# Deeper x-tile prefetch and statistics lookahead in batch 0's start phase, with first-group QKV released per column chunk

A Trainium2 kernel in raw Bass, reviewed for correctness before it was run.

## The reference

~~~python
import numpy as np
import jax
import jax.numpy as jnp
def _softmax(x, axis=-1):
    return jax.nn.softmax(x, axis=axis)
def _gelu(x):
    return jax.nn.gelu(x, approximate=True)
def _silu(x):
    return jax.nn.silu(x)
def _sigmoid(x):
    return jax.nn.sigmoid(x)
def _layernorm(x, axis=-1, eps=1e-05):
    m = jnp.mean(x, axis=axis, keepdims=True)
    v = jnp.var(x, axis=axis, keepdims=True)
    return (x - m) / jnp.sqrt(v + eps)
def _scatter_add(tgt, idx, src, axis=0):
    return tgt.at[idx].add(src)
def _segment_sum(src, seg, n):
    return jax.ops.segment_sum(src, seg, n)
kernel_name = 'mk_adaln_d1_jaxref_r2_6effe8'
def setup_inputs(seed: int=0):
    np.random.seed(seed)
    _w = jnp.asarray
    def _L0_attn_setup():
        import jax, jax.numpy as jnp
        import numpy as np
        B, T, C, H = (2, 1024, 512, 16)
        HS = C // H
        def _rope_cos_sin(t, hs):
            pos = jnp.arange(t, dtype=jnp.float32)[:, None]
            i = jnp.arange(1, hs // 2 + 1, dtype=jnp.float32)[None]
            theta = 1.0 / 10000.0 ** (2.0 * (i - 1.0) / hs)
            ang = pos * theta
            return (jnp.cos(ang), jnp.sin(ang))
        def _apply_rope(u, cos, sin):
            u2 = u.reshape(*u.shape[:-1], HS // 2, 2)
            x0, x1 = (u2[..., 0], u2[..., 1])
            c = cos[None, None]
            s = sin[None, None]
            r0 = x0 * c - x1 * s
            r1 = x0 * s + x1 * c
            return jnp.stack([r0, r1], axis=-1).reshape(u.shape)
        key = jax.random.key(seed)
        ks = jax.random.split(key, 5)
        return {'x': jax.random.normal(ks[0], (B, T, C), dtype=jnp.float32), 'W_qkv': jax.random.normal(ks[1], (C, 3 * C), dtype=jnp.float32) * 0.02, 'b_qkv': jax.random.normal(ks[2], (3 * C,), dtype=jnp.float32) * 0.02, 'W_proj': jax.random.normal(ks[3], (C, C), dtype=jnp.float32) * 0.02, 'b_proj': jax.random.normal(ks[4], (C,), dtype=jnp.float32) * 0.02}
    _L0_attn_in = _L0_attn_setup()
    def _L0_ffn_setup():
        import jax, jax.numpy as jnp
        import numpy as np
        S, B, D, H, DH = (2048, 8, 512, 16, 64)
        def _forward(x, Wg, Wq, bq, Wkv, bkv, Wo, bo, ln_g, ln_b):
            s_len, bsz, d_model = x.shape
            n_head, _, d_head = Wq.shape
            cap = s_len // n_head
            scale = 1.0 / d_head ** 0.5
            h = jnp.transpose(x, (1, 0, 2))
            t = h
            probs = jax.nn.softmax(h @ Wg, axis=-1)
            scores = jnp.transpose(probs, (0, 2, 1))
            _, idx = jax.lax.top_k(scores, cap)
            idx = jnp.sort(idx, axis=-1)
            hg = jnp.take_along_axis(h[:, None, :, :], idx[..., None], axis=2)
            hg = jnp.transpose(hg, (1, 0, 2, 3))
            q = jnp.einsum('hbcd,hde->hbce', hg, Wq) + bq[:, None, None, :]
            kv = jnp.einsum('hbcd,hde->hbce', hg, Wkv) + bkv[:, None, None, :]
            k, v = jnp.split(kv, 2, axis=-1)
            att = jnp.einsum('hbid,hbjd->hbij', q, k) * scale
            p = jax.nn.softmax(att, axis=1)
            av = jnp.einsum('hbij,hbjd->hbid', p, v)
            ao = jnp.einsum('hbid,hde->hbie', av, Wo) + bo
            tok = jnp.transpose(idx, (1, 0, 2))
            b_ids = jnp.arange(bsz)[None, :, None]
            outs = jnp.zeros_like(t).at[b_ids, tok].add(ao)
            y = t + outs
            mu = jnp.mean(y, axis=-1, keepdims=True)
            var = jnp.var(y, axis=-1, keepdims=True)
            yn = (y - mu) * jax.lax.rsqrt(var + 1e-05) * ln_g + ln_b
            return jnp.transpose(yn, (1, 0, 2))
        key = jax.random.key(seed)
        ks = jax.random.split(key, 6)
        s = 0.02
        return {'x': jax.random.normal(ks[0], (S, B, D), jnp.float32), 'attn_mask': jnp.zeros((S, S), jnp.bool_), 'Wg': jax.random.normal(ks[1], (D, H), jnp.float32) * s, 'Wq': jax.random.normal(ks[2], (H, D, DH), jnp.float32) * s, 'bq': jnp.zeros((H, DH), jnp.float32), 'Wkv': jax.random.normal(ks[3], (H, D, 2 * DH), jnp.float32) * s, 'bkv': jnp.zeros((H, 2 * DH), jnp.float32), 'Wo': jax.random.normal(ks[4], (H, DH, D), jnp.float32) * s, 'bo': jnp.zeros((D,), jnp.float32), 'ln_g': jnp.ones((D,), jnp.float32), 'ln_b': jnp.zeros((D,), jnp.float32)}
    _L0_ffn_in = _L0_ffn_setup()
    _L0_c = _w((lambda *s: np.random.randn(*s).astype(np.float32) * 0.05)(4, 512))
    _L0_wmod = _w((lambda *s: np.random.randn(*s).astype(np.float32) * 0.05)(512, 6 * 512) * 512 ** (-0.5))
    _d = {'L0_attn_x': _L0_attn_in['x'], 'L0_attn_W_qkv': _L0_attn_in['W_qkv'], 'L0_attn_b_qkv': _L0_attn_in['b_qkv'], 'L0_attn_W_proj': _L0_attn_in['W_proj'], 'L0_attn_b_proj': _L0_attn_in['b_proj'], 'L0_ffn_attn_mask': _L0_ffn_in['attn_mask'], 'L0_ffn_Wg': _L0_ffn_in['Wg'], 'L0_ffn_Wq': _L0_ffn_in['Wq'], 'L0_ffn_bq': _L0_ffn_in['bq'], 'L0_ffn_Wkv': _L0_ffn_in['Wkv'], 'L0_ffn_bkv': _L0_ffn_in['bkv'], 'L0_ffn_Wo': _L0_ffn_in['Wo'], 'L0_ffn_bo': _L0_ffn_in['bo'], 'L0_ffn_ln_g': _L0_ffn_in['ln_g'], 'L0_ffn_ln_b': _L0_ffn_in['ln_b'], 'L0_c': _L0_c, 'L0_wmod': _L0_wmod}
    _x0 = _d['L0_attn_x']
    _d['L0_attn_x'] = jax.random.normal(jax.random.fold_in(jax.random.key(seed), 1), (4, 2048, 512), dtype=_x0.dtype)
    del _x0
    return _d
def reference(L0_attn_x, L0_attn_W_qkv, L0_attn_b_qkv, L0_attn_W_proj, L0_attn_b_proj, L0_ffn_attn_mask, L0_ffn_Wg, L0_ffn_Wq, L0_ffn_bq, L0_ffn_Wkv, L0_ffn_bkv, L0_ffn_Wo, L0_ffn_bo, L0_ffn_ln_g, L0_ffn_ln_b, L0_c, L0_wmod):
    def _L0_attn_ref(x, W_qkv, b_qkv, W_proj, b_proj):
        import jax, jax.numpy as jnp
        import numpy as np
        B, T, C, H = (2, 1024, 512, 16)
        HS = C // H
        def _rope_cos_sin(t, hs):
            pos = jnp.arange(t, dtype=jnp.float32)[:, None]
            i = jnp.arange(1, hs // 2 + 1, dtype=jnp.float32)[None]
            theta = 1.0 / 10000.0 ** (2.0 * (i - 1.0) / hs)
            ang = pos * theta
            return (jnp.cos(ang), jnp.sin(ang))
        def _apply_rope(u, cos, sin):
            u2 = u.reshape(*u.shape[:-1], HS // 2, 2)
            x0, x1 = (u2[..., 0], u2[..., 1])
            c = cos[None, None]
            s = sin[None, None]
            r0 = x0 * c - x1 * s
            r1 = x0 * s + x1 * c
            return jnp.stack([r0, r1], axis=-1).reshape(u.shape)
        b, t, c = x.shape
        qkv = x @ W_qkv + b_qkv
        qkv = qkv.reshape(b, t, H, 3 * HS).transpose(0, 2, 1, 3)
        q, k, v = jnp.split(qkv, 3, axis=-1)
        cos, sin = _rope_cos_sin(t, HS)
        q = _apply_rope(q, cos, sin)
        k = _apply_rope(k, cos, sin)
        att = jnp.einsum('bhqd,bhkd->bhqk', q, k) / jnp.sqrt(jnp.float32(HS))
        causal = jnp.tril(jnp.ones((t, t), dtype=bool))[None, None]
        att = jnp.where(causal, att, jnp.float32(-1000000000.0))
        att = jax.nn.softmax(att, axis=-1)
        y = jnp.einsum('bhqk,bhkd->bhqd', att, v)
        y = y.transpose(0, 2, 1, 3).reshape(b, t, c)
        return y @ W_proj + b_proj
    def _L0_ffn_ref(x, attn_mask, Wg, Wq, bq, Wkv, bkv, Wo, bo, ln_g, ln_b):
        import jax, jax.numpy as jnp
        import numpy as np
        S, B, D, H, DH = (2048, 8, 512, 16, 64)
        def _forward(x, Wg, Wq, bq, Wkv, bkv, Wo, bo, ln_g, ln_b):
            s_len, bsz, d_model = x.shape
            n_head, _, d_head = Wq.shape
            cap = s_len // n_head
            scale = 1.0 / d_head ** 0.5
            h = jnp.transpose(x, (1, 0, 2))
            t = h
            probs = jax.nn.softmax(h @ Wg, axis=-1)
            scores = jnp.transpose(probs, (0, 2, 1))
            _, idx = jax.lax.top_k(scores, cap)
            idx = jnp.sort(idx, axis=-1)
            hg = jnp.take_along_axis(h[:, None, :, :], idx[..., None], axis=2)
            hg = jnp.transpose(hg, (1, 0, 2, 3))
            q = jnp.einsum('hbcd,hde->hbce', hg, Wq) + bq[:, None, None, :]
            kv = jnp.einsum('hbcd,hde->hbce', hg, Wkv) + bkv[:, None, None, :]
            k, v = jnp.split(kv, 2, axis=-1)
            att = jnp.einsum('hbid,hbjd->hbij', q, k) * scale
            p = jax.nn.softmax(att, axis=1)
            av = jnp.einsum('hbij,hbjd->hbid', p, v)
            ao = jnp.einsum('hbid,hde->hbie', av, Wo) + bo
            tok = jnp.transpose(idx, (1, 0, 2))
            b_ids = jnp.arange(bsz)[None, :, None]
            outs = jnp.zeros_like(t).at[b_ids, tok].add(ao)
            y = t + outs
            mu = jnp.mean(y, axis=-1, keepdims=True)
            var = jnp.var(y, axis=-1, keepdims=True)
            yn = (y - mu) * jax.lax.rsqrt(var + 1e-05) * ln_g + ln_b
            return jnp.transpose(yn, (1, 0, 2))
        return _forward(x, Wg, Wq, bq, Wkv, bkv, Wo, bo, ln_g, ln_b)
    x = L0_attn_x
    mod = (_silu(L0_c) @ L0_wmod).reshape(L0_c.shape[0], 6, 1, -1)
    sa, ca, ga, sb, cb, gb = (mod[:, 0], mod[:, 1], mod[:, 2], mod[:, 3], mod[:, 4], mod[:, 5])
    ga = (2 * (ga >= 0) - 1) * jnp.maximum(jnp.abs(ga), 0.25)
    gb = (2 * (gb >= 0) - 1) * jnp.maximum(jnp.abs(gb), 0.25)
    h = _layernorm(x, axis=-1) * (1 + ca) + sa
    x = x + ga * _L0_attn_ref(h, L0_attn_W_qkv, L0_attn_b_qkv, L0_attn_W_proj, L0_attn_b_proj)
    h = _layernorm(x, axis=-1) * (1 + cb) + sb
    x = x + gb * _L0_ffn_ref(h, L0_ffn_attn_mask, L0_ffn_Wg, L0_ffn_Wq, L0_ffn_bq, L0_ffn_Wkv, L0_ffn_bkv, L0_ffn_Wo, L0_ffn_bo, L0_ffn_ln_g, L0_ffn_ln_b)
    return x
_drawn_inputs = setup_inputs
def setup_inputs(seed=0):
    import zlib
    import numpy as np
    out = dict(_drawn_inputs(seed))
    spreads = {'L0_ffn_bq': (0.0, 0.1),
     'L0_ffn_bkv': (0.0, 0.1),
     'L0_ffn_bo': (0.0, 0.1),
     'L0_ffn_ln_g': (1.0, 0.6),
     'L0_ffn_ln_b': (0.0, 0.996)}
    factors = {'L0_attn_W_qkv': 8.0,
     'L0_attn_b_qkv': 8.0,
     'L0_attn_W_proj': 8.0,
     'L0_attn_b_proj': 35.051}
    for name, (base, spread) in spreads.items():
        noise = np.random.default_rng([zlib.crc32(name.encode()), seed]).standard_normal(out[name].shape)
        drawn = base * np.exp(spread * noise) if base else spread * noise
        out[name] = jnp.asarray(drawn.astype(out[name].dtype))
    for name, factor in factors.items():
        out[name] = (out[name] * factor).astype(out[name].dtype)
    return out
~~~

## The kernel before

This version passed the check below.

Parts that the change does not touch are left out, as marked.

~~~python
from contextlib import ExitStack
import concourse.bass as bass
from concourse import mybir
ALU = mybir.AluOpType
ACT = mybir.ActivationFunctionType
AX = mybir.AxisListType
F32 = mybir.dt.float32
F16 = mybir.dt.float16
BF16 = mybir.dt.bfloat16
P = 128
EPS = 1e-5
W_SCALE = 64.0
M_SCALE = 256.0
MASKED = -1e30
def wait_value(count):
    return max(count, 0) if isinstance(count, int) else count
def adaln_block_kernel(nc, x, w_qkv, b_qkv, w_proj, b_proj, ln_g, ln_b, c, w_mod, b_cols, rope, out):
    B, T, C = x.shape
    N_QKV = w_qkv.shape[1]
    HS = 32
    H = C // HS
    HG = P // HS
    NG = H // HG
    KC = C // P
    NT = T // P
    QC = 512
    TPC = QC // P
    NC_ = T // QC
    GW = HG * 3 * HS
    R = 3 * HS
    RM = R + 2
    SCALE = float(HS) ** -0.5
    STEPS = [(cq, kt) for cq in range(NC_) for kt in range(TPC * (cq + 1))]
    UNITS = [(qt, kc) for qt in range(NT) for kc in range(qt // TPC + 1)]
    NS = len(STEPS)
    assert len(UNITS) == NS
    PAIRS = [s for s, (cq, kt) in enumerate(STEPS) if kt < TPC * cq and kt % 2 == 0]
    NP = len(PAIRS)
    LEAVE = {cq: max(i for i, (q, _) in enumerate(STEPS) if q == cq) + 1 for cq in range(NC_ - 1)}
    LEAVE[NC_ - 1] = -1
    FAST = {"leave": 0, 0: 1, 1: 1, 2: 2, 3: 2, "norm": 2, "high": 3, "low": 4, "store": 5}
    LATE = {0: 2, 1: 2, 2: 3, 3: 3, "norm": 3, "high": 4, "low": 4, "store": 5}
    SLOW = {"leave": 0, 0: 1, 1: 2, 2: 3, 3: 4, "norm": 4, "high": 5, "low": 6, "store": 7}
# ... lines 44 to 50 left out
    HEAD_AT = {6 + 2 * k: k for k in range(NT)}
    OWN_AT = {start + 2 * k: TPC * cq + k for cq, start in enumerate((12, 20, 31)) for k in range(TPC)}
    FIRST_TAIL = 2
# ... lines 54 to 92 left out
    ot_d = nc.dram_tensor("attn_out_T", (B, P, NG, 2, T), F16, kind="Internal").ap()
    mod_d = nc.dram_tensor("modulation", (B, 8, C), F32, kind="Internal").ap()
    w16_d = nc.dram_tensor("w_qkv_halves", (P, 2, KC, N_QKV), F16, kind="Internal").ap()
    with ExitStack() as ctx:
        def sb(name, shape, dt):
            return ctx.enter_context(nc.sbuf_tensor(name, shape, dt))
        def sem(name):
            return ctx.enter_context(nc.semaphore(name))
# ... lines 101 to 133 left out
        colmod = sb("colmod", [P, 2, KC], F32)
        stats = sb("stats", [P, 2, 6], F32)
        mv = sb("mv", [P, 2, 2], F32)
        mv2 = sb("mv2", [P, 2, 2], F32)
        rstd = sb("rstd", [P, 2, 1], F32)
        rstd2 = sb("rstd2", [P, 2, 1], F32)
        vare = sb("vare", [P, 2, 1], F32)
        shift = sb("shift", [P, 2, 1], F32)
        neg_half = sb("neg_half", [P, 1], F32)
        neg_one = sb("neg_one", [P, 1], F32)
# ... lines 144 to 148 left out
        NB2 = 2 * HG * T
        stage_wmod = [qk_words[:, 0:2 * KC * C].rearrange("p (k n) -> p k n", k=KC),
                      qk_words[:, NB2 // 2:NB2 // 2 + 4 * KC * C].rearrange("p (k n) -> p k n", k=KC)]
        stage_w16 = prob[:].rearrange("p a b h q -> p (a b h q)").bitcast(F16).rearrange(
            "p (a k n) -> p a k n", a=2, k=KC)
        first_rows = qk_words[0:B, 2 * KC * C:(2 * KC + 2) * C].rearrange("p (m n) -> p m n", n=C)
        late_rows = prob[:].rearrange("p a b h q -> p (a b h q)")[0:B, 0:6 * C].rearrange("p (m n) -> p m n", n=C)
        prow = bc[0:B, 0:5, :]
        end_x = psum2[:].rearrange("p a h q -> p (a h) q")
        end_wk, end_x1 = (prob[:].rearrange("p a b h q -> p (a b h) q")[:, TPC * i:TPC * (i + 1), :] for i in range(2))
        spare_half = prob[:, 2].rearrange("p b h q -> p (b h q)").bitcast(F16)[:, 0:4 * QC].rearrange(
            "p (k a q) -> p k a q", k=2, a=2)
        def halves(c):
            return spare_half if c % 2 == 0 else half
        def tail_buffers(b, t):
            if isinstance(b, int) and b == B - 1 and t >= NT - TPC:
                i = t - (NT - TPC)
                return end_x[:, i, :], end_wk[:, i, :], end_x1[:, i, :]
            return xs[:, t % 2, :], wk[:, t % 2, :], x1[:, t % 2, :]
        NBK = 3
        ps_scores = [ctx.enter_context(nc.psum_tensor(f"ps_scores{i}", [P, QC], F32)) for i in range(NBK)]
        ps_out = ctx.enter_context(nc.psum_tensor("ps_out", [P, QC], F32))
        ps_den = ctx.enter_context(nc.psum_tensor("ps_den", [P, QC], F32))
        ring = [ctx.enter_context(nc.psum_tensor(f"ring{i}", [P, QC], F32)) for i in range(NBK)]
        mod_banks = ps_scores[0:2] + [ps_out, ps_den, ps_out, ps_den]
        c_ld, w_ld, wp_ld, wm_ld, row_ld, rope_ld = (sem(n) for n in ("c_ld", "w_ld", "wp_ld", "wm_ld", "row_ld", "rope_ld"))
        late_wm_ld = [sem(f"late_wm_ld{i}") for i in range(2)]
        start_x_ld = [sem(f"start_x_ld{i}") for i in range(TPC)]
        w_hi, wqkv_split, wproj_split, w_st = (sem(n) for n in ("w_hi", "wqkv_split", "wproj_split", "w_st"))
        consts, silu_e, silu_done, mod_mm, mod_read, mod_row, mod_st, scale_rows = (
            sem(n) for n in ("consts", "silu_e", "silu_done", "mod_mm", "mod_read", "mod_row", "mod_st", "scale_rows"))
        turn_free = sem("turn_free")
        col_ld, bc_ld, ot_dma = (sem(n) for n in ("col_ld", "bc_ld", "ot_dma"))
        x_ld, ot_ld, out_dma = ([sem(f"{n}{i}") for i in range(2)] for n in ("x_ld", "ot_ld", "out_dma"))
        wg_ld = sem("wg_ld")
        head_stat, head_rstd, head_norm, head_scaled, head_hi, head_done = (
            sem(n) for n in ("head_stat", "head_rstd", "head_norm", "head_scaled", "head_hi", "head_done"))
        qk_mm, v_mm, x_evac, v_evac, turned, hi_done, lo_done = (
            sem(n) for n in ("qk_mm", "v_mm", "x_evac", "v_evac", "turned", "hi_done", "lo_done"))
        turn_ld = [sem(f"turn_ld{i}") for i in range(2)]
        stack_dma = [[sem(f"stack_dma{i}_{j}") for j in range(2)] for i in range(2)]
        ring_full, ring_free = sem("ring_full"), sem("ring_free")
        max_split, max_turned, max_rows, max_dma = (
            sem(n) for n in ("max_split", "max_turned", "max_rows", "max_dma"))
        scores_done, exp_done, prob_used, pair_sum, pair_used = (
            sem(n) for n in ("scores_done", "exp_done", "prob_used", "pair_sum", "pair_used"))
        sums_left, recip_done, out_normed, out_hi, out_split, end_split = (
            sem(n) for n in ("sums_left", "recip_done", "out_normed", "out_hi", "out_split", "end_split"))
        tail_x_bias, tail_x1_sum, tail_stats1, tail_rstd1, tail_x1_shift, tail_stats2, tail_rstd2, tail_done = (
            sem(n) for n in ("tail_x_bias", "tail_x1_sum", "tail_stats1", "tail_rstd1", "tail_x1_shift",
                             "tail_stats2", "tail_rstd2", "tail_done"))
        def job_base(b):
            return 0 if b == 0 else NT * b - NT // 2
        freed_by = ["act"] * NT + ["dve"] * (NS * HG)
        for b in range(B):
# ... lines 204 to 217 left out
        def job(G, c, kind):
            return 2 * (NC_ * G + c) + kind
        def batches(body):
            n = NS * HG + NT
            for b in range(B):
                n = body(b, b == 0, b == B - 1, n)
            return n
        block = ctx.enter_context(nc.Block())
        @block.sync
        def _(sp):
            def load_x(b, t, to=None):
                if not isinstance(b, int):
                    sp.wait_ge(mod_st, 32)
                sp.dma_start(xs[:, t % 2, :] if to is None else to, x[b, t * P:(t + 1) * P, :]).then_inc(x_ld[t % 2], 16)
            def load_columns(b):
                with nc.allow_non_contiguous_dma(reason="a batch's columns of the modulation, 1024 words"):
# ... lines 234 to 237 left out
                    "p a k n -> p (a k) n")).then_inc(wg_ld, 16)
                sp.dma_start(bv[:], b_qkv[g * GW + 2 * P:(g + 1) * GW].rearrange("(a n) -> a n", a=1).to_broadcast(
                    [P, P])).then_inc(wg_ld, 16)
            with nc.allow_non_contiguous_dma(reason="c transposed, 2048 words"):
                for k in range(KC):
                    sp.dma_start(cT[:, k, :], c[:, k * P:(k + 1) * P].rearrange("b p -> p b")).then_inc(c_ld, 16)
            sp.dma_start(stage_wqkv, w_qkv.rearrange("(k p) n -> p k n", p=P)).then_inc(w_ld, 16)
            sp.dma_start(stage_wmod[0], w_mod.rearrange("(k p) n -> p k n", p=P)[:, :, 0:2 * C]).then_inc(wm_ld, 16)
            def start_x(t):
                sp.dma_start(end_x[:, t % TPC, :], x[0, t * P:(t + 1) * P, :]).then_inc(start_x_ld[t % TPC], 16)
            for t in range(2):
                start_x(t)
            sp.dma_start(bqk[:], b_cols).then_inc(rope_ld, 16)
            sp.dma_start(stage_wproj, w_proj.rearrange("(k p) n -> p k n", p=P)).then_inc(wp_ld, 16)
            for t in range(2, TPC):
                start_x(t)
            sp.wait_ge(wqkv_split, 1)
            sp.dma_start(w16_d, stage_w16).then_inc(w_st, 16)
            sp.wait_ge(mod_row, 1)
            sp.dma_start(mod_d[:, 0:2, :], first_rows).then_inc(mod_st, 16)
            sp.wait_ge(mod_st, 16)
            load_columns(0)
            sp.wait_ge(w_st, 16)
            load_group(0)
            for i in range(TPC):
                sp.wait_ge(head_norm, i + 1)
                start_x(TPC + i)
                if i % 2 == 1:
                    part = i // 2
                    sp.dma_start(stage_wmod[1][:, :, 2 * part * C:2 * (part + 1) * C], w_mod.rearrange(
                        "(k p) n -> p k n", p=P)[:, :, 2 * (part + 1) * C:2 * (part + 2) * C]).then_inc(late_wm_ld[part], 16)
            for i, row in enumerate((b_proj, ln_g, ln_b)):
                sp.dma_start(prow[:, i, :], row.rearrange("(a n) -> a n", a=1).to_broadcast([B, C])).then_inc(row_ld, 16)
            def load_turn(S):
                if S >= 2:
                    sp.wait_ge(turned, 2 * (S - 1))
                c = S % NC_
                sp.dma_start(turn[:, S % 2], rope[:, :, c * QC:(c + 1) * QC]).then_inc(turn_ld[S % 2], 16)
            def stack_halves(G, c, kind):
                j = job(G, c, kind)
                sp.wait_ge(lo_done, j + 1)
                for r, a in enumerate((0, 0, 1) if kind == 0 else (0, 1, 0)):
                    sp.dma_start(qk[r * HS:(r + 1) * HS, G % 2, kind, :, c * QC:(c + 1) * QC],
                                 halves(c)[:, kind, a, :]).then_inc(stack_dma[kind][c % 2], 16)
            def qkv(G, before, row_load, tail_load):
                for c in range(NC_):
                    if c > 0:
                        stack_halves(G, c - 1, 1)
                    if G < NG * B - 1 or c < NC_ - 1:
                        load_turn(NC_ * G + c + 1)
                    if c == 0 and before is not None:
                        maxima_rows(before, before % 2)
                    if c == 0:
                        row_load()
# ... lines 292 to 305 left out
            def tail_loads(b, t, xs_use, count):
                Z = NT * b + t
# ... lines 308 to 325 left out
            def body(b, first, last, n):
                for g in range(NG):
# ... lines 328 to 331 left out
                    def tail_load(at):
                        if at in tail:
                            t = tail[at]
                            Z = NT * (b - 1) + t
# ... lines 336 to 346 left out
                    for s in range(NS):
                        cq = leaving(s, "store", bool(own))
                        if cq == NC_ - 1 and g == 0 and not first:
                            store_ot(b - 1, NG - 1, cq)
                        elif cq is not None and not (cq == NC_ - 1 and g == 0):
                            store_ot(b, g - (cq == NC_ - 1), cq)
                        if s + 2 != FIRST_TAIL:
# ... lines 354 to 362 left out
                        if own and s == NS - 2:
                            sp.wait_ge(pair_used, NP * (NG * B - 1))
                            sp.wait_ge(tail_x_bias, NT * B - TPC)
                            for t in range(NT - TPC, NT):
                                load_x(B - 1, t, end_x[:, t - (NT - TPC), :])
                            end_attention(NT - TPC)
                        if s == 0 and head:
                            load_columns(b + 1)
                        if s + 5 in head:
                            t = head[s + 5]
                            if t >= 2 or first:
                                sp.wait_ge(head_norm, NT * (b + 1) + t - 1)
                            elif t == 0:
                                sp.wait_ge(tail_done, NT * (b - 1) + 2 * T0)
                            load_x(b + 1, t)
            def store_ot(b, g, cq):
                sp.wait_ge(out_split, NC_ * (NG * b + g) + cq + 1)
                sp.wait_ge(mod_st, 32)
                sp.dma_start(ot_d[b, :, g, :, cq * QC:(cq + 1) * QC], ot16[:]).then_inc(ot_dma, 16)
            for t in range(2 * TPC, NT):
                sp.wait_ge(head_norm, t - TPC + 1)
                start_x(t)
            load_turn(0)
            sp.wait_ge(mod_row, 2)
            sp.dma_start(mod_d[:, 2:8, :], late_rows).then_inc(mod_st, 16)
            sp.wait_ge(mod_st, 32)
            qkv(0, None, lambda: None, lambda: None)
            sp.wait_ge(v_evac, NC_)
            load_group(1)
            batches(body)
            end_attention(NT - 2)
# ... lines 394 to 398 left out
        def _(pool):
# ... lines 400 to 417 left out
            def inv_std(dst, src):
                pool.tensor_tensor(vare[:, 0, :], src[:, 1:2], eps_t[:], ALU.add)
                pool.drain()
                return pool.tensor_tensor(dst, vare[:, 0, :], neg_half[:], ALU.pow)
            def head_tile(b, t):
                pool.wait_ge(head_stat, NT * b + t + 1)
                if b == 0:
                    pool.wait_ge(head_norm, wait_value(t - 1))
                inverse = inv_std(rstd[:, t % 2, :], mv[:, t % 2, :])
                if b == 0 and t < 2 * TPC:
                    inverse.then_inc(head_rstd, 1)
                else:
                    pool.tensor_tensor(shift[:, t % 2, :], mv[:, t % 2, 0:1], neg_one[:], ALU.mult)
                    pool.drain()
                    pool.tensor_tensor(shift[:, t % 2, :], shift[:, t % 2, :], rstd[:, t % 2, :], ALU.mult).then_inc(
                        head_rstd, 1)
            def head_low(b, t):
                pool.wait_ge(head_hi, NT * b + t + 1)
                pool.tensor_tensor(hT[:, 1, :, t * P:(t + 1) * P], x1[:, t % 2, :].rearrange("p (k q) -> p k q", k=KC),
                                   hT[:, 0, :, t * P:(t + 1) * P], ALU.subtract).then_inc(head_done, 1)
            def add_pair(G, j):
                s = PAIRS[j]
# ... lines 440 to 458 left out
            def tail_stage(b, t, stage, use, job):
                Z = NT * b + t
                i = t % 2
                if stage == 0:
# ... lines 463 to 465 left out
                    pool.wait_ge(out_dma[i], 16 * (NT // 2 * b + t // 2))
                    pool.tensor_tensor(x1[:, i, :], wk[:, i, :], xs[:, i, :], ALU.add).then_inc(tail_x1_sum, 1)
                elif stage == 1:
                    tail_inverse1(b, t)
# ... lines 470 to 472 left out
            def tail_inverse1(b, t):
                pool.wait_ge(tail_stats1, NT * b + t + 1)
                inv_std(rstd[:, t % 2, :], mv[:, t % 2, :]).then_inc(tail_rstd1, 1)
                x_, _, x1_ = tail_buffers(b, t)
                pool.tensor_tensor(x_, x1_, bc[:, 5, :], ALU.add).then_inc(tail_x1_shift, 1)
            def tail_inverse2(b, t):
                pool.drain()
                pool.wait_ge(tail_stats2, NT * b + t + 1)
                inv_std(rstd2[:, t % 2, :], mv2[:, t % 2, :]).then_inc(tail_rstd2, 1)
            for t in range(2):
                pool.drain()
                head_tile(0, t)
            for t in range(NT):
                if t + 2 < NT:
                    pool.drain()
                    head_tile(0, t + 2)
                head_low(0, t)
            pool.wait_ge(mod_mm, 6)
            pool.wait_ge(mod_st, 16)
            for par in range(2):
                pool.drain()
                pool.memset(qk[R:RM, par, 1, :, :], M_SCALE)
            pool.drain().then_inc(scale_rows, 1)
            def body(b, first, last, n):
                jobs = job_base(b)
                for g in range(NG):
                    G = NG * b + g
# ... lines 500 to 504 left out
                    for s in range(NS):
# ... lines 506 to 524 left out
                        if s + 2 in head:
                            head_tile(b + 1, head[s + 2])
                            pool.drain()
                        if s - 2 in head:
                            head_low(b + 1, head[s - 2])
                        for stage, out_stage in (("norm", out_norm), ("low", out_low)):
                            cq = leaving(s, stage, bool(own))
                            if cq is not None and not (cq == NC_ - 1 and g == 0 and first):
                                out_stage(G - (cq == NC_ - 1), cq)
                return n
            batches(body)
            for t in range(NT - TPC, NT):
# ... lines 537 to 544 left out
        def _(act):
# ... lines 546 to 551 left out
            def start_evac(t, use):
                act.wait_ge(head_done, wait_value(t - 1))
                act.wait_ge(ring_full, use + 1)
                for k in range(KC):
                    scaled = act.activation(x1[:, t % 2, k * P:(k + 1) * P], ring[use % NBK][:, k * P:(k + 1) * P],
                                            ACT.Identity, bias=colmod[:, 0, k:k + 1], scale=colmod[:, 1, k:k + 1])
                scaled.then_inc(turn_free, 1)
            def start_normed(t):
                act.wait_ge(head_rstd, t + 1)
                act.activation(wk[:, t % 2, :], end_x[:, t % TPC, :], ACT.Identity, bias=shift[:, t % 2, :],
                               scale=rstd[:, t % 2, :]).then_inc(head_norm, 1)
            def start_high(t):
                act.drain()
                act.copy(hT[:, 0, :, t * P:(t + 1) * P],
                         x1[:, t % 2, :].rearrange("p (k q) -> p k q", k=KC)).then_inc(head_hi, 1)
            def leave_qk(G, g, c, kind):
                j = job(G, c, kind)
                act.wait_ge(qk_mm, j + 1)
                act.wait_ge(lo_done, wait_value(j - 1))
                bias = bqk[:, 2 * g + kind:2 * g + kind + 1]
                for lo in (0, P // 2):
                    hi = P // 2 - lo
                    act.activation(xw[lo:lo + P // 2, j % 2, :], ps_scores[kind][hi:hi + P // 2, :], ACT.Identity,
                                   bias=bias[hi:hi + P // 2, :], scale=1.0 / W_SCALE)
                act.activation(xr[:, j % 2, :], ps_scores[kind][:, :], ACT.Identity, bias=bias,
                               scale=1.0 / W_SCALE).then_inc(x_evac, 1)
            def high(G, c, kind):
# ... lines 579 to 584 left out
                act.copy(halves(c)[:, kind, 0, :], xr[:, j % 2, :]).then_inc(hi_done, 1)
            def qkv(G, g, before):
                for c in range(NC_):
                    leave_qk(G, g, c, 0)
                    leave_qk(G, g, c, 1)
                    if c == 0 and before is not None:
                        maxima(before)
                    if c < NC_ - 1:
                        for kind in range(2):
# ... lines 594 to 610 left out
            def body(b, first, last, n):
                for g in range(NG):
                    G = NG * b + g
# ... lines 614 to 621 left out
                    for s, (cq, kt) in enumerate(STEPS):
                        w = QC - P * max(kt - TPC * cq, 0)
                        S = NS * G + s
# ... lines 625 to 658 left out
            def head_normed(b, t):
# ... lines 660 to 662 left out
                act.activation(wk[:, t % 2, :], xs[:, t % 2, :], ACT.Identity, bias=shift[:, t % 2, :],
                               scale=rstd[:, t % 2, :]).then_inc(head_norm, 1)
            def head_evac(b, t, use):
                if t == 0:
                    act.wait_ge(col_ld, 32 * (b + 1))
                    for i in range(2):
                        act.wait_ge(out_dma[i], wait_value(16 * (NT // 2 * (b - 2) + T0)))
                act.wait_ge(head_done, NT * b + t - 1)
                act.wait_ge(ring_full, use + 1)
                for k in range(KC):
                    scaled = act.activation(x1[:, t % 2, k * P:(k + 1) * P], ring[use % NBK][:, k * P:(k + 1) * P],
                                            ACT.Identity, bias=colmod[:, 0, k:k + 1], scale=colmod[:, 1, k:k + 1])
                scaled.then_inc(turn_free, 1)
                act.drain().then_inc(head_scaled, 1)
# ... lines 677 to 691 left out
        def _(dve):
            def head_stats(b, t, job):
                dve.wait_ge(x_ld[t % 2], 16 * (job + 1))
                dve.wait_ge(head_rstd, wait_value(NT * b + t - 1))
                dve.bn_stats(stats[:, t % 2, :], xs[:, t % 2, :])
                dve.drain()
                dve.bn_aggr(mv[:, t % 2, :], stats[:, t % 2, :]).then_inc(head_stat, 1)
            dve.wait_ge(silu_e, 1)
            dve.tensor_scalar(eT[:], eT[:], 1.0, None, ALU.add)
            dve.drain()
            dve.reciprocal(eT[:], eT[:])
            dve.drain()
            dve.tensor_tensor(cT[:], cT[:], eT[:], ALU.mult).then_inc(silu_done, 1)
            def start_stats(t):
                dve.wait_ge(start_x_ld[t % TPC], 16 * (t // TPC + 1))
                dve.wait_ge(head_rstd, wait_value(t - 1))
                dve.bn_stats(stats[:, t % 2, :], end_x[:, t % TPC, :])
                dve.drain()
                dve.bn_aggr(mv[:, t % 2, :], stats[:, t % 2, :]).then_inc(head_stat, 1)
            def start_normed(t):
                dve.wait_ge(head_rstd, t + 1)
                dve.tensor_scalar(wk[:, t % 2, :], end_x[:, t % TPC, :], mv[:, t % 2, 0:1], rstd[:, t % 2, :],
                                  ALU.subtract, ALU.mult).then_inc(head_norm, 1)
            def mod_rows(j):
                src = mod_banks[j][0:B, :]
                gate = prow[:, 3, :]
                sign = prow[:, 4, :]
                dve.wait_ge(mod_mm, j + 1)
                if j == 0:
                    dve.tensor_copy(first_rows[:, 0, :], src)
                elif j == 1:
                    dve.tensor_scalar(first_rows[:, 1, :], src, 1.0, None, ALU.add)
                    dve.drain().then_inc(mod_row, 1)
                elif j == 3:
                    dve.tensor_copy(late_rows[:, 3, :], src).then_inc(mod_read, 1)
                elif j == 4:
                    dve.tensor_scalar(late_rows[:, 2, :], src, 1.0, None, ALU.add).then_inc(mod_read, 1)
                else:
                    dve.tensor_copy(gate, src).then_inc(mod_read, 1)
                    dve.drain()
                    dve.tensor_scalar(sign, gate, 0.0, None, ALU.is_ge)
                    dve.tensor_scalar(late_rows[:, 5, :], gate, 0.0, None, ALU.is_lt)
                    dve.drain()
                    dve.scalar_tensor_tensor(sign, gate, 0.25, sign, ALU.max, ALU.mult)
# ... lines 736 to 739 left out
                    if j == 2:
                        dve.tensor_scalar(late_rows[:, 0, :], gate, 1.0 / W_SCALE, None, ALU.mult)
                        dve.tensor_tensor(late_rows[:, 1, :], gate, prow[:, 0, :], ALU.mult)
                    else:
                        dve.tensor_tensor(late_rows[:, 4, :], gate, prow[:, 1, :], ALU.mult)
                        dve.tensor_tensor(late_rows[:, 5, :], gate, prow[:, 2, :], ALU.mult)
                    dve.drain()
            dve.wait_ge(w_hi, 1)
            dve.scalar_tensor_tensor(stage_w16[:, 1], stage_wqkv, W_SCALE, stage_w16[:, 0], ALU.mult,
                                     ALU.subtract).then_inc(wqkv_split, 1)
            for j in range(2):
                mod_rows(j)
            for t in range(2):
                start_stats(t)
                start_normed(t)
            dve.wait_ge(w_hi, 2)
            dve.scalar_tensor_tensor(wp16[:, 1], stage_wproj, W_SCALE, wp16[:, 0], ALU.mult, ALU.subtract).then_inc(
                wproj_split, 1)
            dve.memset(mpart[:], -3e38)
            dve.drain()
            def turned_parts(G, c, kind):
                j = job(G, c, kind)
                S = NC_ * G + c
                dve.wait_ge(turn_ld[S % 2], 16 * (S // 2 + 1))
                dve.wait_ge(x_evac, j + 1)
                dve.tensor_tensor(xw[:, j % 2, :], xw[:, j % 2, :], turn[:, S % 2, 1, :], ALU.mult)
                dve.tensor_tensor(xr[:, j % 2, :], xr[:, j % 2, :], turn[:, S % 2, 0, :], ALU.mult)
                dve.drain()
            def turned_sum(G, c, kind):
                j = job(G, c, kind)
# ... lines 770 to 774 left out
            def leave_v(G, c):
                dve.wait_ge(v_mm, NC_ * G + c + 1)
                bias = bv[:].rearrange("p (o n) -> p o n", o=1).to_broadcast([P, TPC, P])
                dve.scalar_tensor_tensor(v32[:, G % 2, TPC * c:TPC * (c + 1), :],
                                         ps_scores[2][:].rearrange("p (t n) -> p t n", t=TPC), 1.0 / W_SCALE, bias,
                                         ALU.mult, ALU.add).then_inc(v_evac, 1)
            def qkv(G):
# ... lines 782 to 797 left out
            def maxima(G):
# ... lines 799 to 804 left out
                dve.scalar_tensor_tensor(nm16[:, 1, :], nmax[:], 1.0 / M_SCALE, nm16[:, 0, :], ALU.mult,
                                         ALU.subtract).then_inc(max_split, 1)
            def out_reciprocal(G, cq, part):
                dve.wait_ge(sums_left, NC_ * G + cq + 1)
                cols = slice(part * P, (part + 1) * P)
# ... lines 810 to 815 left out
            def tail_product(b, t, use):
# ... lines 817 to 819 left out
                if t in (2 * T0, 2 * T0 + 1) and b < B - 2:
                    dve.wait_ge(head_scaled, NT * (b + 2))
                dve.tensor_tensor(wk[:, t % 2, :], ring[use % NBK][:, :], bc[:, 0, :], ALU.mult).then_inc(ring_free, 1)
            def tail_stage(b, t, stage):
                Z = NT * b + t
                i = t % 2
                if stage == 1:
                    dve.wait_ge(tail_x1_sum, Z + 1)
                    dve.bn_stats(stats[:, i, :], x1[:, i, :])
                    dve.drain()
                    dve.bn_aggr(mv[:, i, :], stats[:, i, :]).then_inc(tail_stats1, 1)
                elif stage == 2:
                    dve.wait_ge(tail_rstd1, Z + 1)
                    dve.scalar_tensor_tensor(wk[:, i, :], x1[:, i, :], mv[:, i, 0:1], bc[:, 2, :], ALU.subtract, ALU.mult)
                elif stage == 3:
                    dve.drain()
                    dve.bn_stats(stats[:, i, :], wk[:, i, :])
                    dve.drain()
                    dve.bn_aggr(mv2[:, i, :], stats[:, i, :]).then_inc(tail_stats2, 1)
                else:
                    dve.wait_ge(tail_rstd2, Z + 1)
                    dve.scalar_tensor_tensor(wk[:, i, :], wk[:, i, :], mv2[:, i, 0:1], bc[:, 4, :], ALU.subtract, ALU.mult)
            def tail_second_row(b, t, stage):
# ... lines 843 to 846 left out
                else:
                    dve.wait_ge(tail_x1_shift, NT * b + t + 1)
                    dve.scalar_tensor_tensor(x1[:, i, :], wk[:, i, :], rstd2[:, i, :], xs[:, i, :], ALU.mult,
                                             ALU.add).then_inc(tail_done, 1)
            def tail_first(b, t, use):
                x_, wk_, x1_ = tail_buffers(b, t)
                Z = NT * b + t
# ... lines 854 to 861 left out
                dve.drain()
                dve.bn_stats(stats[:, i, :], x1_)
                dve.drain()
                dve.bn_aggr(mv[:, i, :], stats[:, i, :]).then_inc(tail_stats1, 1)
            def tail_second(b, t):
                _, wk_, x1_ = tail_buffers(b, t)
                i = t % 2
                dve.wait_ge(tail_rstd1, NT * b + t + 1)
                dve.scalar_tensor_tensor(wk_, x1_, mv[:, i, 0:1], bc[:, 2, :], ALU.subtract, ALU.mult)
                dve.drain()
                dve.scalar_tensor_tensor(wk_, wk_, rstd[:, i, :], bc[:, 3, :], ALU.mult, ALU.add)
                dve.drain()
                dve.bn_stats(stats[:, i, :], wk_)
                dve.drain()
                dve.bn_aggr(mv2[:, i, :], stats[:, i, :]).then_inc(tail_stats2, 1)
            def tail_third(b, t):
                x_, wk_, x1_ = tail_buffers(b, t)
                i = t % 2
                dve.wait_ge(tail_rstd2, NT * b + t + 1)
                dve.wait_ge(tail_x1_shift, NT * b + t + 1)
                dve.scalar_tensor_tensor(wk_, wk_, mv2[:, i, 0:1], bc[:, 4, :], ALU.subtract, ALU.mult)
                dve.drain()
                dve.scalar_tensor_tensor(x1_, wk_, rstd2[:, i, :], x_, ALU.mult, ALU.add).then_inc(tail_done, 1)
            for t in range(NT):
                if t + 2 < NT:
                    start_stats(t + 2)
                if t + 2 < 2 * TPC:
                    dve.wait_ge(ring_full, t + 1)
                    start_normed(t + 2)
                if t >= 2 * TPC and t % 2 == 1:
                    j = 2 + (t - 2 * TPC) // 2
                    if j == 2:
                        dve.wait_ge(row_ld, 48)
                        dve.wait_ge(w_st, 16)
                    mod_rows(j)
# ... lines 897 to 904 left out
            def body(b, first, last, n):
                jobs = job_base(b)
                for g in range(NG):
                    G = NG * b + g
# ... lines 909 to 975 left out
        def _(pe):
# ... lines 977 to 991 left out
            def head_turn(b, t, use):
                pe.wait_ge(head_norm, NT * b + t + 1)
                bank_free(use)
                for k in range(KC):
                    mm = pe.transpose(ring[use % NBK][:, k * P:(k + 1) * P], wk[:, t % 2, k * P:(k + 1) * P], ident[:])
                mm.then_inc(ring_full, 1)
            def turn_maxima(G):
                pe.wait_ge(max_split, G + 1)
                pe.transpose(ring[0][:, 0:P // 2].bitcast(F16), nm16[:].rearrange("p a n -> p (a n)"),
                             ident16[:]).then_inc(max_turned, 1)
            def qkv(G, before):
                pe.wait_ge(wg_ld, 32 * (G + 1))
                for c in range(NC_):
                    for kind in range(2):
                        qk_job(G, c, kind)
                    if c == 0 and before is not None:
                        turn_maxima(before)
                    v_job(G, c)
            def qk_job(G, c, kind):
                if c > 0:
                    pe.wait_ge(x_evac, job(G, c - 1, kind) + 1)
                i = 0
                for a, w in ((0, 0), (0, 1), (1, 0)):
# ... lines 1015 to 1074 left out
            def values(G, par, s, paired):
# ... lines 1076 to 1080 left out
                for h in range(HG):
                    mm = pe.matmul(ps_out[h * HS:(h + 1) * HS, q0:QC], v32[:, par, kt, h * HS:(h + 1) * HS],
                                   prob[:, s % 3, h // 2, h % 2, 0:QC - q0], start=kt == 0,
                                   stop=kt == TPC * (cq + 1) - 1)
                if kt < TPC * cq and paired:
                    mm.then_inc(prob_used, 1)
            def denominators(G, s, paired):
# ... lines 1088 to 1096 left out
                if kt >= TPC * cq or not paired:
                    q0 = P * max(kt - TPC * cq, 0)
                    for h in range(HG):
                        mm = pe.matmul(ps_den[h * HS:(h + 1) * HS, q0:QC], ones[:],
                                       prob[:, s % 3, h // 2, h % 2, 0:QC - q0], start=kt == 0,
                                       stop=kt == TPC * (cq + 1) - 1)
                    mm.then_inc(prob_used, 1)
            for t in range(NT):
                head_turn(0, t, t)
                if t >= 2 * TPC and t % 2 == 0:
                    j = 2 + (t - 2 * TPC) // 2
                    pe.wait_ge(late_wm_ld[j // 2 - 1], 16)
                    if j >= 4:
                        pe.wait_ge(mod_read, j - 3)
                    mod_product(j)
            pe.wait_ge(head_done, NT)
            qkv(0, None)
            for u in range(NS):
                for h in range(HG):
                    unit_scores(0, h, u, NT + HG * u + h)
            def body(b, first, last, n):
                for g in range(NG):
                    G = NG * b + g
                    par = g % 2
                    nxt = not (last and g == NG - 1)
                    if nxt:
                        if g == NG - 1:
                            pe.wait_ge(head_done, NT * (b + 2))
                        qkv(G + 1, G)
                    else:
# ... lines 1127 to 1162 left out
_INS = ["L0_attn_x", "L0_attn_W_qkv", "L0_attn_b_qkv", "L0_attn_W_proj", "L0_attn_b_proj", "L0_ffn_ln_g",
# ... lines 1164 to 1180 left out
def kernel(**inputs):
# ... lines 1182 to 1193 left out
    for name, value in named:
        a = _np.ascontiguousarray(value)
        arrays[f"in_{name}_dram"] = a
        args.append(nc.dram_tensor(f"in_{name}_dram", a.shape, _mybir.dt.from_np(a.dtype), kind="ExternalInput").ap())
    out = nc.dram_tensor("out_0_dram", inputs["L0_attn_x"].shape, _mybir.dt.float32, kind="ExternalOutput").ap()
# ... lines 1199 to 1202 left out
~~~

## The change

The start phase of batch 0 is meant to stall less on loads and on the serial chain from statistics to inverse deviation to normalisation. The x tiles now rotate through ten slots, the four of `end_x` plus six in the upper half of `prob`, which is free once the fp16 weight halves are stored. The Vector and Pool engines run statistics and inverse deviations three tiles ahead instead of two. The first QKV pass waits only for the four head tiles of each column chunk, so TensorE can start before all sixteen tiles are finished.

~~~diff
--- before.py
+++ after.py
@@ -154,8 +154,12 @@
         first_rows = qk_words[0:B, 2 * KC * C:(2 * KC + 2) * C].rearrange("p (m n) -> p m n", n=C)
         late_rows = prob[:].rearrange("p a b h q -> p (a b h q)")[0:B, 0:6 * C].rearrange("p (m n) -> p m n", n=C)
         prow = bc[0:B, 0:5, :]
         end_x = psum2[:].rearrange("p a h q -> p (a h) q")
+        more_x = prob[:].rearrange("p a b h q -> p (a b h) q")[:, 6:12, :]
+        def start_tile(t):
+            i = t % 10
+            return more_x[:, i - TPC, :] if i >= TPC else end_x[:, i, :]
         end_wk, end_x1 = (prob[:].rearrange("p a b h q -> p (a b h) q")[:, TPC * i:TPC * (i + 1), :] for i in range(2))
         spare_half = prob[:, 2].rearrange("p b h q -> p (b h q)").bitcast(F16)[:, 0:4 * QC].rearrange(
             "p (k a q) -> p k a q", k=2, a=2)
         def halves(c):
@@ -172,9 +176,9 @@
         ring = [ctx.enter_context(nc.psum_tensor(f"ring{i}", [P, QC], F32)) for i in range(NBK)]
         mod_banks = ps_scores[0:2] + [ps_out, ps_den, ps_out, ps_den]
         c_ld, w_ld, wp_ld, wm_ld, row_ld, rope_ld = (sem(n) for n in ("c_ld", "w_ld", "wp_ld", "wm_ld", "row_ld", "rope_ld"))
         late_wm_ld = [sem(f"late_wm_ld{i}") for i in range(2)]
-        start_x_ld = [sem(f"start_x_ld{i}") for i in range(TPC)]
+        start_x_ld = [sem(f"start_x_ld{i}") for i in range(10)]
         w_hi, wqkv_split, wproj_split, w_st = (sem(n) for n in ("w_hi", "wqkv_split", "wproj_split", "w_st"))
         consts, silu_e, silu_done, mod_mm, mod_read, mod_row, mod_st, scale_rows = (
             sem(n) for n in ("consts", "silu_e", "silu_done", "mod_mm", "mod_read", "mod_row", "mod_st", "scale_rows"))
         turn_free = sem("turn_free")
@@ -243,9 +247,9 @@
                     sp.dma_start(cT[:, k, :], c[:, k * P:(k + 1) * P].rearrange("b p -> p b")).then_inc(c_ld, 16)
             sp.dma_start(stage_wqkv, w_qkv.rearrange("(k p) n -> p k n", p=P)).then_inc(w_ld, 16)
             sp.dma_start(stage_wmod[0], w_mod.rearrange("(k p) n -> p k n", p=P)[:, :, 0:2 * C]).then_inc(wm_ld, 16)
             def start_x(t):
-                sp.dma_start(end_x[:, t % TPC, :], x[0, t * P:(t + 1) * P, :]).then_inc(start_x_ld[t % TPC], 16)
+                sp.dma_start(start_tile(t), x[0, t * P:(t + 1) * P, :]).then_inc(start_x_ld[t % 10], 16)
             for t in range(2):
                 start_x(t)
             sp.dma_start(bqk[:], b_cols).then_inc(rope_ld, 16)
             sp.dma_start(stage_wproj, w_proj.rearrange("(k p) n -> p k n", p=P)).then_inc(wp_ld, 16)
@@ -257,14 +261,16 @@
             sp.dma_start(mod_d[:, 0:2, :], first_rows).then_inc(mod_st, 16)
             sp.wait_ge(mod_st, 16)
             load_columns(0)
             sp.wait_ge(w_st, 16)
+            for t in range(TPC, 10):
+                start_x(t)
             load_group(0)
-            for i in range(TPC):
-                sp.wait_ge(head_norm, i + 1)
-                start_x(TPC + i)
-                if i % 2 == 1:
-                    part = i // 2
+            for t in range(10, NT):
+                sp.wait_ge(head_norm, t - 9)
+                start_x(t)
+                if t in (11, 13):
+                    part = (t - 11) // 2
                     sp.dma_start(stage_wmod[1][:, :, 2 * part * C:2 * (part + 1) * C], w_mod.rearrange(
                         "(k p) n -> p k n", p=P)[:, :, 2 * (part + 1) * C:2 * (part + 2) * C]).then_inc(late_wm_ld[part], 16)
             for i, row in enumerate((b_proj, ln_g, ln_b)):
                 sp.dma_start(prow[:, i, :], row.rearrange("(a n) -> a n", a=1).to_broadcast([B, C])).then_inc(row_ld, 16)
@@ -378,11 +384,8 @@
             def store_ot(b, g, cq):
                 sp.wait_ge(out_split, NC_ * (NG * b + g) + cq + 1)
                 sp.wait_ge(mod_st, 32)
                 sp.dma_start(ot_d[b, :, g, :, cq * QC:(cq + 1) * QC], ot16[:]).then_inc(ot_dma, 16)
-            for t in range(2 * TPC, NT):
-                sp.wait_ge(head_norm, t - TPC + 1)
-                start_x(t)
             load_turn(0)
             sp.wait_ge(mod_row, 2)
             sp.dma_start(mod_d[:, 2:8, :], late_rows).then_inc(mod_st, 16)
             sp.wait_ge(mod_st, 32)
@@ -478,15 +481,15 @@
             def tail_inverse2(b, t):
                 pool.drain()
                 pool.wait_ge(tail_stats2, NT * b + t + 1)
                 inv_std(rstd2[:, t % 2, :], mv2[:, t % 2, :]).then_inc(tail_rstd2, 1)
-            for t in range(2):
+            for t in range(3):
                 pool.drain()
                 head_tile(0, t)
             for t in range(NT):
-                if t + 2 < NT:
+                if t + 3 < NT:
                     pool.drain()
-                    head_tile(0, t + 2)
+                    head_tile(0, t + 3)
                 head_low(0, t)
             pool.wait_ge(mod_mm, 6)
             pool.wait_ge(mod_st, 16)
             for par in range(2):
@@ -557,9 +560,9 @@
                                             ACT.Identity, bias=colmod[:, 0, k:k + 1], scale=colmod[:, 1, k:k + 1])
                 scaled.then_inc(turn_free, 1)
             def start_normed(t):
                 act.wait_ge(head_rstd, t + 1)
-                act.activation(wk[:, t % 2, :], end_x[:, t % TPC, :], ACT.Identity, bias=shift[:, t % 2, :],
+                act.activation(wk[:, t % 2, :], start_tile(t), ACT.Identity, bias=shift[:, t % 2, :],
                                scale=rstd[:, t % 2, :]).then_inc(head_norm, 1)
             def start_high(t):
                 act.drain()
                 act.copy(hT[:, 0, :, t * P:(t + 1) * P],
@@ -702,16 +705,16 @@
             dve.reciprocal(eT[:], eT[:])
             dve.drain()
             dve.tensor_tensor(cT[:], cT[:], eT[:], ALU.mult).then_inc(silu_done, 1)
             def start_stats(t):
-                dve.wait_ge(start_x_ld[t % TPC], 16 * (t // TPC + 1))
+                dve.wait_ge(start_x_ld[t % 10], 16 * (t // 10 + 1))
                 dve.wait_ge(head_rstd, wait_value(t - 1))
-                dve.bn_stats(stats[:, t % 2, :], end_x[:, t % TPC, :])
+                dve.bn_stats(stats[:, t % 2, :], start_tile(t))
                 dve.drain()
                 dve.bn_aggr(mv[:, t % 2, :], stats[:, t % 2, :]).then_inc(head_stat, 1)
             def start_normed(t):
                 dve.wait_ge(head_rstd, t + 1)
-                dve.tensor_scalar(wk[:, t % 2, :], end_x[:, t % TPC, :], mv[:, t % 2, 0:1], rstd[:, t % 2, :],
+                dve.tensor_scalar(wk[:, t % 2, :], start_tile(t), mv[:, t % 2, 0:1], rstd[:, t % 2, :],
                                   ALU.subtract, ALU.mult).then_inc(head_norm, 1)
             def mod_rows(j):
                 src = mod_banks[j][0:B, :]
                 gate = prow[:, 3, :]
@@ -750,14 +753,16 @@
             for j in range(2):
                 mod_rows(j)
             for t in range(2):
                 start_stats(t)
+            for t in range(2):
                 start_normed(t)
             dve.wait_ge(w_hi, 2)
             dve.scalar_tensor_tensor(wp16[:, 1], stage_wproj, W_SCALE, wp16[:, 0], ALU.mult, ALU.subtract).then_inc(
                 wproj_split, 1)
             dve.memset(mpart[:], -3e38)
             dve.drain()
+            start_stats(2)
             def turned_parts(G, c, kind):
                 j = job(G, c, kind)
                 S = NC_ * G + c
                 dve.wait_ge(turn_ld[S % 2], 16 * (S // 2 + 1))
@@ -882,10 +887,10 @@
                 dve.scalar_tensor_tensor(wk_, wk_, mv2[:, i, 0:1], bc[:, 4, :], ALU.subtract, ALU.mult)
                 dve.drain()
                 dve.scalar_tensor_tensor(x1_, wk_, rstd2[:, i, :], x_, ALU.mult, ALU.add).then_inc(tail_done, 1)
             for t in range(NT):
-                if t + 2 < NT:
-                    start_stats(t + 2)
+                if t + 3 < NT:
+                    start_stats(t + 3)
                 if t + 2 < 2 * TPC:
                     dve.wait_ge(ring_full, t + 1)
                     start_normed(t + 2)
                 if t >= 2 * TPC and t % 2 == 1:
@@ -1001,8 +1006,10 @@
                              ident16[:]).then_inc(max_turned, 1)
             def qkv(G, before):
                 pe.wait_ge(wg_ld, 32 * (G + 1))
                 for c in range(NC_):
+                    if before is None:
+                        pe.wait_ge(head_done, TPC * (c + 1))
                     for kind in range(2):
                         qk_job(G, c, kind)
                     if c == 0 and before is not None:
                         turn_maxima(before)
@@ -1108,9 +1115,8 @@
                     pe.wait_ge(late_wm_ld[j // 2 - 1], 16)
                     if j >= 4:
                         pe.wait_ge(mod_read, j - 3)
                     mod_product(j)
-            pe.wait_ge(head_done, NT)
             qkv(0, None)
             for u in range(NS):
                 for h in range(HG):
                     unit_scores(0, h, u, NT + HG * u + h)
~~~

## The check

The check is the build for the chip, then a run in the instruction-level simulator with its race detector on. The run must end, and the outputs must be finite and agree with the reference within bounds. The ways it can end:

A. it passes
B. a data race: two accesses to the same memory (SBUF, PSUM or DRAM) that nothing orders, a PSUM bank conflict among them
C. a semaphore race: a wait that different increments can meet, or an increment or clear that is not ordered with a wait and can change what the wait sees
D. deadlock or hang: instructions wait on each other for ever, whether the build finds the cycle, the simulator stops, or the run times out
E. NaN or inf turns up in an output or on the way
F. wrong values: finite, but they differ from the reference by more than the check allows
G. a read of memory that was never written or still holds another tile's data, or an access out of bounds
H. the build refuses the kernel: no space, an operand or instruction that the hardware rules do not allow, or a check of the builder such as low-precision accumulation
I. the chip stops the program with an error

## The review, before the run

Sizes: NT = 16, TPC = 4, NC_ = 4, and `prob` is 12 rows of 512 words.

**Slots in `prob`.** `stage_w16` covers all 6144 words, and `more_x` is rows 6 to 11. Tiles 4 to 9 are loaded after `sp.wait_ge(w_st, 16)`, so the store has finished reading. `late_rows` is rows 0 to 5, which is disjoint. `spare_half` is rows 8 and 9, where tiles 6 and 7 lie. It is written only after `qk_mm`, and PE reaches that after `head_turn(0, 15)`, hence after every norm. Safe.

**Slot reuse.** Tile t ≥ 10 waits `head_norm >= t - 9`, so norm(t-10) is done. `start_x_ld[t % 10]` is awaited at 16 or 32, with one load in flight per semaphore. Safe.

**`mv`, `rstd`, `shift`.** stats(t) waits `head_rstd >= t - 1`, and DVE runs norm(t-2) one trip earlier with a drain before `bn_aggr`. Pool's tile t waits `head_norm >= t - 1`. `vare` has a drain before each reuse. Safe if `head_norm` counts norms in order.

**Per-chunk QKV.** Only Pool increments `head_done`, after `head_hi`. Chunk c reads columns 512c to 512c+511, which are tiles 4c to 4c+3. The `ps_scores` banks have no other user then: mod rows 0 and 1 were read before the first statistics. Safe.

**Deadlock.** Pool's `head_tile(t+3)` needs norm(t+1). That needs tile t-1 transposed, then the evacuation of t-4, then `head_done >= t - 5`, while Pool has already done t low parts. SP's last start wait is `head_norm >= 6`, so the row loads precede `mod_rows(2)`. No cycle found.

**`head_norm` at the handover, the least trusted place.** DVE increments it for tiles 0 to 7 and ACT for tiles 8 to 15. A count shared by two engines identifies a tile only if norm(7) comes before norm(8).

Before the change, DVE trip t=5 ran stats(7) and then norm(7), and stats(8) came on trip 6. `head_stat >= 9` therefore implied norm(7), and the chain through `head_tile(8)` and `head_rstd >= 9` carried that to ACT.

Now trip t=5 runs `start_stats(t + 3)`, which is stats(8), before `start_normed(t + 2)`, which is norm(7). The remaining conditions on ACT's norm(8) are these:
- `head_rstd >= 9`, from Pool's `head_tile(8)`, which waits `head_stat >= 9` and `head_norm >= 7`. That covers norms 0 to 6 only.
- Freedom of `wk[:, 0]`, obtained through `start_evac(6)`: `ring_full >= 7`, which again needs `head_norm >= 7`, and `head_done >= 5`.

None of these includes norm(7). DVE's norm(7) waits `ring_full >= 6` and `head_rstd >= 8` and may still be pending. The seven earlier increments plus either norm(7) or norm(8) bring the count to 8.

Two waits sit at 8: PE's `head_turn(0, 7)` and Pool's `head_tile(0, 9)`. If norm(8) arrives first, PE transposes `wk[:, 1]` before tile 7 is in it. The Trainium skill's architecture page says engines run in parallel and synchronise only through semaphores, so likely timing is no ordering.

The ACT loop that places `start_normed(8)` is not shown. A call after `start_evac(7)` would close the hole, because `ring_full >= 8` follows PE's own wait. The function has no `ring_full` wait of its own, and both DVE's loop and the double-buffered `shift` use a distance of two, so a call after `start_evac(6)` is the natural reading.

In the usual timing norm(7) finishes first, so values would probably be right. The detector should object to the unordered increments.

**Numerics and build.** The arithmetic is unchanged. Six more semaphores bring the visible total to about 85 of the 256 on the core, of which some are reserved, and no SBUF is added.

Chances: A 19%, B 10%, C 62%, D 4%, E 1%, F 2%, G 1%, H 1%, I 0%.

Forecast: C

## The result

The version failed with a semaphore race.

~~~text
SemaphoreRace: Activation (I-5118) increments semaphore 143:head_norm from 8 to 9 and is not ordered after PE (I-25312)'s wait for it >= 8, which can be met by DVE (I-16708) (incremented it to 8) and also by this update: on hardware the wait may pass after either.
~~~

## The repair

A later version passed the same check. Against the failing version:

~~~diff
--- before.py
+++ after.py
@@ -555,18 +555,20 @@
             def start_evac(t, use):
                 act.wait_ge(head_done, wait_value(t - 1))
                 act.wait_ge(ring_full, use + 1)
                 for k in range(KC):
                     scaled = act.activation(x1[:, t % 2, k * P:(k + 1) * P], ring[use % NBK][:, k * P:(k + 1) * P],
                                             ACT.Identity, bias=colmod[:, 0, k:k + 1], scale=colmod[:, 1, k:k + 1])
                 scaled.then_inc(turn_free, 1)
             def start_normed(t):
                 act.wait_ge(head_rstd, t + 1)
+                if t == 2 * TPC:
+                    act.wait_ge(head_norm, t)
                 act.activation(wk[:, t % 2, :], start_tile(t), ACT.Identity, bias=shift[:, t % 2, :],
                                scale=rstd[:, t % 2, :]).then_inc(head_norm, 1)
             def start_high(t):
                 act.drain()
                 act.copy(hT[:, 0, :, t * P:(t + 1) * P],
                          x1[:, t % 2, :].rearrange("p (k q) -> p k q", k=KC)).then_inc(head_hi, 1)
             def leave_qk(G, g, c, kind):
                 j = job(G, c, kind)
                 act.wait_ge(qk_mm, j + 1)
~~~

## Why

**The fault.** `head_norm` counts normalised head tiles, and in batch 0 two engines increment it. DVE normalises tiles 0 and 1 before its loop. It normalises tiles 2 to 7 under `if t + 2 < 2 * TPC`, which makes eight increments. ACT takes over at tile 8, the first tile for which Pool computes `shift`. A count of 8 therefore means "tile 7 is ready" only if ACT's first increment cannot precede DVE's eighth.

Before the change that order came indirectly. DVE's trip t=5 issued `start_normed(7)`, and trip t=6 issued `start_stats(8)`. The `dve.drain()` inside `start_stats` stands before the `bn_aggr` that increments `head_stat`, so `head_stat` at 9 implied that norm(7) had finished. Pool's `head_tile(0, 8)` waits for that value, and ACT's `start_normed(8)` waits for `head_rstd` at 9.

The lines that break the chain are these:

`if t + 3 < NT:`
`start_stats(t + 3)`

The norms keep their distance of two. Trip t=5 now issues `start_stats(8)` first and `start_normed(7)` after it, so `head_stat` at 9 no longer covers norm(7). Pool's other wait in `head_tile(0, 8)` is `head_norm >= 7`, which needs norms 0 to 6 only.

**The message.** PE's wait for 8 is `pe.wait_ge(head_norm, NT * b + t + 1)` with b=0, t=7. In the run DVE raised the count to 8 and ACT then raised it from 8 to 9. Nothing orders ACT's update behind that wait or behind DVE's eighth increment, so either update could be the one that satisfies PE.

The message also narrows the ACT loop that the review could not read. Had `start_normed(8)` come after `start_evac(7)`, the wait on `ring_full` at 8 would have ordered it after PE's wait. Its exact place remains unsettled.

**The repair.** Two lines in ACT's `start_normed` remove the fault:

`if t == 2 * TPC:`
`act.wait_ge(head_norm, t)`

At that point ACT has added nothing to `head_norm`, so 8 can come only from all eight DVE norms. ACT's first increment then always takes the count from 8 to 9, and later increments come from ACT alone, in order. This is a cure, because it puts the missing order into the program. It orders ACT after DVE's increment rather than after PE's wait, and the check accepted that.

**What has nothing to do with it.** The ten slots of `start_tile`, the ten `start_x_ld` semaphores, the SP load order, Pool's lookahead of three and the per-chunk `head_done` wait all remain in the version that passed. Pool's deeper lookahead does not drop the order by itself, because it still waits for `head_stat` at 9.

**Not settled.** The message reports a possible order, not one that occurred. In the run DVE's eighth increment came first. No run shows wrong values.

## On a chip

The program really lacks this order, so harm on a chip is possible: if ACT's norm(8) landed before DVE's norm(7), PE could transpose `wk[:, 1]` before tile 7 is in it, with wrong values and no error. This rests on the code and on the Trainium skill's architecture page, which says the engines run in parallel and synchronise only through semaphores. No chip run is shown, and the simulated run took the harmless order, so how often it would strike is unknown.

## The review in hindsight

The review named the cause and the letter. The deciding step was to treat a count shared by two engines as meaningful only if "norm(7) comes before norm(8)". It then compared DVE's trip t=5 before and after the change, and listed what ACT's norm(8) still waits for. The wait it named first, PE's `head_turn(0, 7)` at 8, is the one in the message. Its remark that norm(7) finishes first in usual timing agrees with DVE's update to 8.

The one open point, where ACT calls `start_normed(8)`, was stated as a condition. The reading taken, a call that does not follow `start_evac(7)`, agrees with the message. The places it closed as safe, among them slot reuse, per-chunk QKV and the absence of a cycle, all stand in the version that passed.

## What to carry to other kernels

When a lookahead is deepened on one step of a chain and not on the next, list which waits had relied on the old program order of the two steps, because a count that used to imply "the later step is done" may stop implying it. Where two engines increment one semaphore in turn and a wait takes the count at the handover to mean the first engine's last increment, look at the handover: the second engine's first increment must be ordered after the first engine's last one. A wait by the second engine on the handover count, placed before its first increment, gave that order here.
